# A change to a kernel

A Trainium2 kernel in raw Bass. Each change is traced through the code before it is run; then its result is given, and at the end why.

## The inputs

From the reference program:

~~~python
kernel_name = 'mk_decoder_postln_d1_seqx_r4_565eb8'
~~~

The reference program's inputs, by name, type and shape:

~~~text
x: float32 [8, 512, 256]
ctx_1024: float32 [8, 512, 256]
L0_attn_Wq: float32 [256, 256]
L0_attn_bq: float32 [256]
L0_attn_Wk: float32 [256, 64]
L0_attn_bk: float32 [64]
L0_attn_Wv: float32 [256, 64]
L0_attn_bv: float32 [64]
L0_attn_Wo: float32 [256, 256]
L0_attn_bo: float32 [256]
L0_xattn_W_Q: float32 [16, 256, 64]
L0_xattn_W_K: float32 [16, 256, 64]
L0_xattn_W_V: float32 [16, 256, 64]
L0_xattn_W_O: float32 [16, 64, 256]
L0_xattn_b_Q: float32 [16, 64]
L0_xattn_b_K: float32 [16, 64]
L0_xattn_b_V: float32 [16, 64]
L0_xattn_b_O: float32 [256]
L0_ffn_gate_w: float32 [256, 64]
L0_ffn_shared_gate_w: float32 [256, 1]
L0_ffn_shared_gate_up_w: float32 [256, 1024]
L0_ffn_shared_down_w: float32 [512, 256]
L0_ffn_expert_gate_up_w: float32 [64, 256, 256]
L0_ffn_expert_down_w: float32 [64, 128, 256]
~~~

## The kernel

This version passes the check below. Parts that the changes do not touch are left out, as marked.

~~~python
from contextlib import ExitStack
import concourse.bass as bass
from concourse import mybir
F32 = mybir.dt.float32
F32R = mybir.dt.float32r
BF16 = mybir.dt.bfloat16
U32 = mybir.dt.uint32
ALU = mybir.AluOpType
ACT = mybir.ActivationFunctionType
AX_X = mybir.AxisListType.X
P = 128
B, SEQ, D = 8, 512, 256
TOK = B * SEQ
NT = SEQ // P
DC = D // P
H = 16
UNITS = H // 2
HD1, KV1 = 16, 4
HD2 = 64
STEPS = UNITS * NT
E, TOPK, CAP = 64, 8, 128
FS = 512
FI = 128
ROW = D + E
NROW = TOK + CAP
EPS = 1e-5
# ... lines 27 to 35 stand in the diff
    for m in range(AHEAD):
        order.append(("M", pairs[m]))
        if m % 3 == 1:
            order.append(("V2", m // 3))
        if m == 2 * NT:
            order.append(("NT", 0))
# ... lines 42 to 59 left out
def cross_attention_timeline(engine):
    order = [("Q2", 0)]
    for n in range(STEPS + 3):
        u = n // NT
        for letter in CROSS[engine][n % NT]:
# ... lines 65 to 68 left out
            if letter == "T" and 0 <= n - 2 < STEPS:
                order.append(("T2", n - 2))
            if letter == "K" and 1 <= u < UNITS - 1:
                order.append(("K2", u + 1))
            if letter == "Q" and u < UNITS - 1:
                order.append(("Q2", u + 1))
# ... lines 75 to 82 stand in the diff
def batch_timeline(engine):
    t = self_attention_timeline()
    fill = [("V2", 6), ("V2", 7), ("K2", 0), ("K2", 1)]
    ln1 = [("ln1", 0), ("norm1", 0)]
    t += [("o1", i) for i in range(2)] + (ln1 + fill if engine == "vector" else fill + ln1)
    t += [("x1T", c) for c in range(DC)] + cross_attention_timeline(engine)
# ... lines 89 to 95 stand in the diff
        "o1": ["o1"], "x1T": ["x1T"], "Q2": ["q2"], "K2": ["k2"], "PV2": ["PV2"], "o2": ["o2"], "x2T": ["x2T"],
        "gate": ["gate"], "keys": ["keys"], "down": ["down"]}
def build(nc, x, ctx, Wq1, bq1, Wk1, bk1, Wv1, bv1, Wo1, bo1, WQ, WK, WV, WO, bQ, bK, bV, bO,
          gate_w, sgate_w, sup_w, sdown_w, eup_w, edown_w, out):
    order = batch_timeline("tensor")
    head = head_timeline()
    g_first = {}
    for kind, n in head:
# ... lines 104 to 107 left out
    for kind, n in order:
# ... lines 109 to 113 left out
    for kind, n in order:
        if kind in ("M", "X", "S2", "up"):
# ... lines 116 to 121 left out
    with ExitStack() as stack:
        def sb(name, shape, dt=F32):
            return stack.enter_context(nc.sbuf_tensor(name, shape, dt))
        def psum(name, shape, dt=F32):
            return stack.enter_context(nc.psum_tensor(name, shape, dt))
        def sem(name):
            return stack.enter_context(nc.semaphore(name))
# ... lines 129 to 132 left out
        S = psum("S", [P, 2, 2, 512])
        T = psum("T", [P, 2, 512])
        G = psum("G", [P, 2, 512])
        ident = sb("ident", [P, P])
        identb = sb("identb", [P, P], BF16)
        maskb = sb("maskb", [P, P], BF16)
        wq1 = sb("wq1", [P, DC, H * HD1])
# ... lines 140 to 149 left out
        bq1c = sb("bq1c", [P, DC])
        bk1c = sb("bk1c", [KV1 * HD1, 1])
        bv1r = sb("bv1r", [P, KV1 * HD1])
        bqc = sb("bqc", [P, UNITS])
        bkc = sb("bkc", [P, UNITS])
        bvc = sb("bvc", [P, UNITS])
        bo1r = sb("bo1r", [P, D])
# ... lines 157 to 162 stand in the diff
        xT = sb("xT", [P, DC, SEQ])
        cT = sb("cT", [P, DC, SEQ])
        x1s = sb("x1s", [P, NT, D])
        x2s = sb("x2s", [P, NT, ROW])
        parts = sb("parts", [P, 2, 2, SEQ], F32R)
        k1parts = sb("k1parts", [KV1 * HD1, 2, SEQ], F32R)
        q1st = sb("q1st", [P, 4, SEQ], F32R)
        k1st = sb("k1st", [P, KV1, SEQ], F32R)
        k2z = sb("k2z", [P, 2, 2, 2, SEQ], F32R)
# ... lines 172 to 174 left out
        v1s = sb("v1s", [P, NT, KV1, 32])
        v2s = sb("v2s", [P, NT, H * HD2])
# ... lines 177 to 181 left out
        pT = sb("pT", [P, 2, 2, NT, SEQ])
# ... lines 183 to 197 left out
        keyv = probs[:, 1, 1, 0:NT * E].rearrange("p (t h e) -> p t h e", t=2, h=2)
        top8 = sb("top8", [P, NT, TOPK])
        gtmp = sb("gtmp", [P, NT, 4])
        sig = sb("sig", [P, NT])
        keys = sb("keys", [P, CAP + SEQ // 2])
        found = sb("found", [P, CAP])
# ... lines 204 to 211 stand in the diff
        idx_add = sb("idx_add", [P, EU], U32)
        xg = v2s[:, :, :].rearrange("p a n -> p (a n)")[:, 0:EU * ROW].rearrange("p (s n) -> p s n", s=EU)
        wup = zT[:, :, :].rearrange("p u n -> p (u n)").rearrange("p (s c n) -> p s c n", s=EU, c=DC)
        wdn = pT[:, 1, 0, :, :].rearrange("p a (b n) -> p (a b) n", b=2)
        xgT = pT[:, 1, 1, 0:2, :].rearrange("p a (s n) -> p (a s) n", s=2)
# ... lines 217 to 224 stand in the diff
        w_values = sem("w_values")
        w_cross = sem("w_cross")
        w_ffn = sem("w_ffn")
        passed = sem("passed")
        x_in = sem("x_in")
# ... lines 230 to 235 stand in the diff
        g_done = [sem("g_done0"), sem("g_done1")]
        hi_done = sem("hi_done")
        base1 = sem("base1")
        base2 = sem("base2")
        parts_out = sem("parts_out")
# ... lines 241 to 250 left out
        s_done = [[sem(f"s_done{slot}{bank}") for bank in range(2)] for slot in range(2)]
# ... lines 252 to 255 left out
        pt_ready = sem("pt_ready")
# ... lines 257 to 261 left out
        ln_done = sem("ln_done")
# ... lines 263 to 265 left out
        keyv_done = sem("keyv_done")
# ... lines 267 to 269 left out
        keys_in = sem("keys_in")
        y0_done = sem("y0_done")
        y0_out = sem("y0_out")
        batch_out = sem("batch_out")
# ... lines 274 to 280 stand in the diff
        idx0_done = sem("idx0_done")
        xg_in = [sem(f"xg_in{i}") for i in range(EU)]
        we_in = [sem(f"we_in{i}") for i in range(EU)]
# ... lines 284 to 286 left out
        e_tanh = sem("e_tanh")
        e_act1 = sem("e_act1")
        e_act = sem("e_act")
# ... lines 290 to 297 stand in the diff
        def g_done_count(b, k):
            return 1 + k // 2 + 1 if b is FIRST else 1 + (G0 // 2) + b * (NG // 2) + k // 2 + 1
        def g_written(eng, b, use, n):
            eng.wait_ge(g_ready, g_uses(b, use, n))
        def head_no(b):
            return 0 if b is FIRST else b + 1
        def g_landed(eng, b, use, n):
            g = (g_first if b is FIRST else g_index)[use, n]
            eng.wait_ge(g_done[g % 2], g_done_count(b, g))
        def g_bank(use, n):
            return G[:, g_index[use, n] % 2, :]
        def g_sem(use, n):
            return g_done[g_index[use, n] % 2]
        def s_written(eng, b, kind, n, bank=1):
            eng.wait_ge(s_ready, 2 * (b * NS + s_index[kind, n]) + bank + 1)
        def s_landed(eng, b, *steps):
# ... lines 314 to 317 left out
            for k, count in sorted(need.items()):
                eng.wait_ge(s_done[k][1], 1 + b * (NS // 2) + count)
        def s_slot(kind, n):
            return S[:, s_index[kind, n] % 2, :, :]
        def s_sem(kind, n, bank):
            return s_done[s_index[kind, n] % 2][bank]
        def alone(eng):
# ... lines 325 to 330 stand in the diff
            return b * STEPS + n
        def turn(eng, copy, b, n):
            u, qt = n // NT, n % NT
# ... lines 334 to 337 left out
            copy(pT[:, u % 2, :, 0:nk, qt * P:(qt + 1) * P],
                 T[:, :, 0:nk * P].rearrange("p j (k n) -> p j k n", k=nk)).then_inc(pt_ready, 1)
        block = stack.enter_context(nc.Block())
        @block.sync
        def _(sp):
            for dst, src in (
# ... lines 344 to 350 left out
                sp.dma_start(dst, src, allow_slow_non_contiguous=True).then_inc(w_head, 16)
            def load_inputs(batch):
                sp.dma_start(xs[:], x[batch].rearrange("o (t p) d -> p (o t) d", p=P)).then_inc(x_in, 16)
                sp.dma_start(cs[:], ctx[batch].rearrange("o (t p) d -> p (o t) d", p=P)).then_inc(c_in, 16)
# ... lines 355 to 361 left out
            def spread_parts(b):
                for c in range(DC):
                    g_landed(sp, b, "q1", c)
                    for part in range(2):
                        sp.dma_start(q_parts[part, c * P:(c + 1) * P, :], parts[:, c, part, :].bitcast(F32)).then_inc(parts_out, 16)
                g_landed(sp, b, "k1", 0)
                sp.dma_start(k_parts.rearrange("s r n -> r s n"), k1parts[:].bitcast(F32)).then_inc(kparts_out, 16)
                sp.wait_ge(kparts_out, 16 * (head_no(b) + 1))
                for blk, part in enumerate((0, 0, 1, 1)):
                    sp.dma_start(k1st[blk * HD1:(blk + 1) * HD1, :, :].bitcast(F32),
                                 k_parts[part].rearrange("(h d) n -> d h n", d=HD1)).then_inc(k1_in, 16)
                sp.wait_ge(parts_out, 1 + 64 * (head_no(b) + 1))
# ... lines 374 to 377 left out
                sp.wait_ge(base1, 1 + head_no(b) + 1)
                alone(sp)
            def place_maxima(b, g):
                g_landed(sp, b, "nt", g)
# ... lines 382 to 388 stand in the diff
                load_inputs(bass.ds((b + 1) % B, 1))
                place_maxima(b, 0)
                place_maxima(b, 1)
# ... lines 392 to 398 left out
            def weights(r, first_turn=False):
                for s in range(EU):
# ... lines 401 to 403 left out
                    sp.dma_start(wup[:, s, :, :], eup_w[bass.ds(n, 1)].rearrange("o (c p) n -> p (o c) n", p=P)).then_inc(we_in[s], 16)
                    sp.dma_start(wdn[:, s, :], edown_w[bass.ds(n, 1)].rearrange("o p n -> p (o n)")).then_inc(we_in[s], 16)
            sp.wait_ge(k1_in, 64 * (B + 1))
            for g in range(3):
                sp.wait_ge(q1_in[g], 80 * (2 * B + 1 if g == 0 else B + 1))
# ... lines 409 to 472 stand in the diff
                    g_written(pool, b, "x1T", 1)
                nc.gpsimd.tensor_tensor(x1s[:], xs[:], bo1r[:].rearrange("p (o n) -> p o n", o=1).to_broadcast([P, NT, D]),
                                        ALU.add).then_inc(base1, 1)
            residual1(FIRST)
            pool.wait_ge(w_cross, 16 * W_CROSS)
            nc.gpsimd.tensor_scalar(bqc[:], bqc[:], HD2 ** -0.5, None, ALU.mult).then_inc(wprep, 1)
            nc.gpsimd.tensor_scalar(wq2[:], wq2[:], HD2 ** -0.5, None, ALU.mult).then_inc(wprep, 1)
            for i in range(4):
                pool.dma_start(sums[1][i * 1024:(i + 1) * 1024, :].rearrange("(a p) n -> p a n", p=P),
                               zero[:, 0:D].rearrange("p (o n) -> p o n", o=1).to_broadcast([P, 8, D])).then_inc(zero_out, 16)
            for i in range(2):
                pool.dma_start(sums[i][TOK:NROW, :], zero[:, 0:D]).then_inc(zero_out, 16)
            pool.dma_start(table[TOK:NROW, :], zero[:, 0:ROW]).then_inc(zero_out, 16)
            def inverse_deviation(k):
                pool.wait_ge(ag_done, NT * (k + 1))
                alone(pool)
                nc.gpsimd.tensor_scalar(varps[:], mv[:, :, 1], EPS, None, ALU.add).then_inc(ve_done, 1)
                pool.wait_ge(ve_done, k + 1)
                nc.gpsimd.tensor_tensor(rstd[:], varps[:], minus_half[:], ALU.pow).then_inc(rs_done, 1)
            with pool.Fori(0, B) as b:
                for kind, n in order:
# ... lines 494 to 499 left out
                    elif kind == "ln1":
                        pool.wait_ge(ln_done, (2 * b + 1) * NT)
                        nc.gpsimd.tensor_tensor(x2s[:, :, 0:D], x1s[:], bo2r[:].rearrange("p (o n) -> p o n", o=1).to_broadcast([P, NT, D]),
                                                ALU.add).then_inc(base2, 1)
                    elif kind == "keys":
                        pool.wait_ge(keyv_done, 1 + b + 1)
                        pool.dma_start(table[bass.ds(b * SEQ, SEQ), :].rearrange("(t p) n -> p t n", p=P), x2s[:]).then_inc(table_out, 16)
                    elif kind == "down" and n == 1:
                        pool.wait_ge(y0_done, 2 * (b + 1))
                        pool.dma_start(sums[0][bass.ds(b * SEQ, SEQ), :].rearrange("(t p) n -> p t n", p=P), y0s).then_inc(y0_out, 16)
                        for stored in (table_out, y0_out):
                            pool.wait_ge(stored, 16 * (b + 1))
                        pool.sem_inc(batch_out, 1)
            pool.wait_ge(zero_out, 16 * 7)
            def gather(s):
                alone(pool)
                pool.indirect_dma_start(out=xg[:, s, :], out_offset=None, in_=table,
                                        in_offset=bass.IndirectOffsetOnAxis(ap=idx_gather[:, s:s + 1], axis=0)).then_inc(xg_in[s], 16)
            def add_and_gather(r, first_turn=False, last_turn=False):
                for s in range(EU):
# ... lines 520 to 525 left out
                    pool.indirect_dma_start(out=sums[s % YS], out_offset=bass.IndirectOffsetOnAxis(ap=idx_add[:, s:s + 1], axis=0),
                                            in_=yo[:, s % PU, :], in_offset=None, compute_op=ALU.add).then_inc(y_add[s], 16)
# ... lines 528 to 533 left out
            with pool.Fori(1, TURNS - 1) as r:
                add_and_gather(r)
            add_and_gather(TURNS - 1, last_turn=True)
            with pool.Fori(0, B) as b:
# ... lines 538 to 545 stand in the diff
                g = index[use, n]
                need = {g % 2: g - 2}
                for r in results:
                    need[index[r] % 2] = max(need.get(index[r] % 2, -2), index[r])
                for parity, k in sorted(need.items()):
                    if b is not FIRST or k >= 0:
                        pe.wait_ge(g_done[parity], g_done_count(b, k))
# ... lines 553 to 563 left out
            def scores(b, kind, n, bank):
                k = s_index[kind, n]
                pe.wait_ge(s_done[k % 2][bank], 1 + b * (NS // 2) + k // 2)
                return S[:, k % 2, bank, :]
            def head_part(b, kind, n):
                if kind == "xT":
                    pe.wait_ge(x_in, 16 * (head_no(b) + 1))
                    transposed(b, "xT", n, xs)
                elif kind == "cT":
                    pe.wait_ge(c_in, 16 * (head_no(b) + 1))
                    transposed(b, "cT", n, cs)
                elif kind == "q1":
                    product(bank(b, "q1", n, ("xT", 0), ("xT", 1)), [wq1[:, c, n * P:(n + 1) * P] for c in range(DC)],
                            [xT[:, c, :] for c in range(DC)]).then_inc(g_ready, 1)
                elif kind == "k1":
                    product(bank(b, "k1", 0)[0:KV1 * HD1, :], [wk1[:, c, :] for c in range(DC)],
                            [xT[:, c, :] for c in range(DC)]).then_inc(g_ready, 1)
                elif kind == "v1":
                    dst = bank(b, "v1", 0)
                    for t in range(NT):
                        i = product(dst[:, t * 64:(t + 1) * 64], [xT[:, c, t * P:(t + 1) * P] for c in range(DC)],
                                    [wv1[:, c, :] for c in range(DC)])
                    i.then_inc(g_ready, 1)
            for kind, n in head:
# ... lines 588 to 593 stand in the diff
                        head_part(b, kind, n)
                    elif kind == "V2":
                        t, half = n // 2, n % 2
                        pe.wait_ge(w_values, 16 * DC) if n == 0 else None
                        product(bank(b, "V2", n), [cT[:, c, t * P:(t + 1) * P] for c in range(DC)],
                                [wv2[:, c, half * 512:(half + 1) * 512] for c in range(DC)]).then_inc(g_ready, 1)
# ... lines 600 to 608 left out
                    elif kind == "NT":
# ... lines 610 to 612 left out
                        nc.tensor.transpose(dst[0:4 * NT, 0:P], negmax1[:, n % 2, :, :].rearrange("p h t -> p (h t)"), ident[:]).then_inc(g_ready, 1)
# ... lines 614 to 620 left out
                    elif kind == "PV1":
# ... lines 622 to 625 left out
                        for h in range(4):
                            at = nc.tensor.matmul(T[32 * h:32 * h + 32, g % 2, :], v1s[:, kt, g, :], p1[:, kt, h, :],
# ... lines 628 to 630 left out
                    elif kind == "SM":
                        pe.wait_ge(z_copied, b * KV1 + n + 1)
                        dst = bank(b, "sm", n)
                        for t in range(NT):
                            at = nc.tensor.matmul(dst[:, 4 * t:4 * t + 4], zT[:, n, t * P:(t + 1) * P], sum_rows[:], start=True, stop=True)
                        at.then_inc(g_ready, 1)
                    elif kind == "RS":
                        dst = bank(b, "rs", n, ("sm", n))
                        for t in range(NT):
                            at = nc.tensor.matmul(dst[:, t * P:(t + 1) * P],
# ... lines 641 to 702 left out
                    elif kind == "x2T":
                        pe.wait_ge(ln_done, (2 * b + 2) * NT)
# ... lines 705 to 712 left out
                    elif kind == "keys":
                        pe.wait_ge(keyv_done, 1 + b + 1)
# ... lines 715 to 719 left out
                    elif kind == "up":
                        for j in range(2):
                            product(scores(b, "up", n, j), [supw[:, c, j * FS + n * P:j * FS + (n + 1) * P] for c in range(DC)],
                                    [xT[:, c, :] for c in range(DC)]).then_inc(s_ready, 1)
                    elif kind == "down":
                        s_landed(pe, b, *(("up", f) for f in range(FS // P)))
                        dst = bank(b, "down", n)
                        for t in range(2):
                            tt = 2 * n + t
# ... lines 729 to 736 stand in the diff
                if s >= PU or not first_turn:
                    pe.wait_ge(e_act, r * EU + s + 1 - PU)
                pe.wait_ge(xg_in[s], 16 * (r + 1))
                for c in range(DC):
                    i = nc.tensor.transpose(bank_of(s)[:, c * P:(c + 1) * P], xg[:, s, c * P:(c + 1) * P], ident[:])
                i.then_inc(e_tr, 1)
            def up(r, s):
# ... lines 744 to 750 left out
            def down(r, s, first_turn):
# ... lines 752 to 754 left out
                nc.tensor.matmul(out_of(s)[:, 0:D], act[:, s % PU, :], wdn[:, s % EU, :], start=True, stop=True).then_inc(e_down, 1)
# ... lines 756 to 769 left out
        def _(a):
            def evac(b, use, n, dst, bias=None):
                g_written(a, b, use, n)
                if bias is None:
                    nc.scalar.copy(dst, g_bank(use, n)).then_inc(g_sem(use, n), 1)
                else:
                    nc.scalar.activation(dst, g_bank(use, n), ACT.Identity, bias=bias).then_inc(g_sem(use, n), 1)
            def softmax(b, n):
# ... lines 778 to 781 left out
                for j in range(2):
                    nc.scalar.activation(probs[:, n % 2, j, 0:w], s_slot("S2", n)[:, j, 0:w], ACT.Exp, bias=negmax[:, n % 4, j:j + 1],
                                             accum_out=rowsum[:, n % 4, j:j + 1]).then_inc(s_sem("S2", n, j), 1)
# ... lines 785 to 790 stand in the diff
                (bvc[:], bV.rearrange("(u j) e -> (j e) u", j=2)),
                (bo2r[:], bO.rearrange("(o n) -> o n", o=1).to_broadcast([P, D])),
                (wo2[:], WO.rearrange("(u j) e d -> (j e) u d", j=2)),
            ]
            for w, src in ((wk2, WK), (wq2, WQ)):
# ... lines 796 to 798 left out
            a.wait_ge(id_zero, 2)
            for g in range(4):
                cross_loads.append((wo1[32 * g:32 * g + HD1, :, :],
                                    Wo1[4 * g * HD1:4 * (g + 1) * HD1, :].rearrange("(kv d) n -> d kv n", kv=KV1)))
            assert len(cross_loads) == W_CROSS
            for dst, src in cross_loads:
# ... lines 805 to 827 stand in the diff
                        head_part(b, kind, n)
                    elif kind in ("x1T", "x2T"):
                        evac(b, kind, n, xT[:, n, :])
# ... lines 831 to 835 left out
                    elif kind == "Q2":
                        g_written(a, b, "q2", n)
                        nc.scalar.activation(parts[:, n % 2, 0, :], g_bank("q2", n), ACT.Identity, bias=bqc[:, n:n + 1]).then_inc(hi_done, 1)
                    elif kind == "K2":
# ... lines 840 to 843 left out
                        i.then_inc(hi_done, 1)
                    elif kind == "NT":
# ... lines 846 to 848 left out
                        nc.scalar.copy(negrow[:], g_bank("nt", n)[0:4 * NT, 0:P]).then_inc(g_sem("nt", n), 1)
                    elif kind == "X":
                        g, i = n
                        if n == (0, 0):
                            a.wait_ge(batch_out, 1 + b)
# ... lines 854 to 865 left out
                    elif kind == "gate":
                        a.wait_ge(gmax_done, b + 1)
                        for t in range(NT):
                            nc.scalar.activation(gexp[:, t, :], g_bank("gate", 0)[:, t * (E + 1):t * (E + 1) + E], ACT.Exp,
                                                 bias=gneg[:, t:t + 1], accum_out=gsum[:, t:t + 1])
                        nc.scalar.activation(gtmp[:, :, 0], g_bank("gate", 0)[:, 0:NT * (E + 1)].rearrange("p (t e) -> p t e", t=NT)[:, :, E],
                                             ACT.Tanh, scale=0.5).then_inc(g_sem("gate", 0), 1)
# ... lines 873 to 876 left out
                        a.sem_inc(g_sem("keys", 0), 1)
# ... lines 878 to 898 left out
        def _(v):
            def low_part(b, event, dst, src, bias, hi):
                v.wait_ge(hi_done, hi_first[event] + 1 if b is FIRST else len(hi_first) + b * len(hi_index) + hi_index[event] + 1)
# ... lines 902 to 914 left out
            def statistics(k, tile, half):
                v.wait_ge(res_done, 2 * k + half + 1)
                for t in (2 * half, 2 * half + 1):
                    nc.vector.bn_stats(stats[:, t, :], tile[:, t, 0:D]).then_inc(st_done, 1)
            def aggregate(k):
                v.wait_ge(st_done, NT * (k + 1))
                alone(v)
                for t in range(NT):
                    nc.vector.bn_aggr(mv[:, t, :], stats[:, t, :]).then_inc(ag_done, 1)
            def normalize(k, tile):
                v.wait_ge(rs_done, k + 1)
# ... lines 926 to 945 stand in the diff
                    low_part(b, ("q1", n), parts[:, n, 1, :], g_bank("q1", n), bq1c[:, n:n + 1], parts[:, n, 0, :]).then_inc(g_sem("q1", n), 1)
# ... lines 947 to 952 stand in the diff
                                                    bv1r[:].rearrange("p (h d) -> p h d", h=KV1), ALU.add)
# ... lines 954 to 959 stand in the diff
                        head_part(b, kind, n)
                    elif kind == "V2":
                        if n < NT and n % 2 == 1:
                            g_written(v, b, "V2", n)
                            nc.vector.tensor_copy(v2s[:, n // 2, 512:1024], g_bank("V2", n)).then_inc(g_sem("V2", n), 1)
                    elif kind == "K2":
                        for j in range(2):
                            r = slice(64 * j, 64 * j + 64)
                            i = low_part(b, ("K2", n), k2z[r, j, n % 2, 1, :], g_bank("k2", n)[r, :], bkc[r, n:n + 1],
                                         k2z[r, j, n % 2, 0, :])
                        i.then_inc(g_sem("k2", n), 1)
                    elif kind == "Q2":
# ... lines 972 to 982 stand in the diff
                        for j in range(2):
                            h = 2 * (i % 2) + j
# ... lines 985 to 987 left out
                    elif kind == "SM":
                        g_written(v, b, "sm", n)
                        nc.vector.reciprocal(rsum1[:], g_bank("sm", n)[:, 0:4 * NT]).then_inc(rsum1_done, 1)
# ... lines 991 to 993 left out
                    elif kind == "RS":
                        g_written(v, b, "rs", n)
                        nc.vector.tensor_tensor(zT[:, n, :], g_bank("rs", n), zT[:, n, :], ALU.mult).then_inc(z_divided, 1)
# ... lines 997 to 1004 left out
                    elif kind in ("o1", "o2"):
                        tile = x1s if kind == "o1" else x2s
                        if n == 0:
                            v.wait_ge(*((base1, 1 + b + 1) if kind == "o1" else (base2, b + 1)))
                        g_written(v, b, kind, n)
                        dst = tile[:, 2 * n:2 * n + 2, 0:D]
                        nc.vector.tensor_tensor(dst, g_bank(kind, n).rearrange("p (t n) -> p t n", t=2), dst, ALU.add).then_inc(res_done, 1)
# ... lines 1012 to 1018 left out
                    elif kind == "gate":
# ... lines 1020 to 1025 left out
                        at = [0]
# ... lines 1027 to 1050 left out
                        nc.vector.tensor_scalar(token_key[:], token_key[:], -float(SEQ), None, ALU.add).then_inc(keyv_done, 1)
                        assert at[0] == GS, at
                    elif kind == "up":
                        v.wait_ge(tanh_done, b * (FS // P) + n + 1)
                        nc.vector.scalar_tensor_tensor(out=hid[:, n, :], in0=tnh[:, n % 2, :], scalar=1.0, in1=s_slot("up", n)[:, 0, :],
                                                       op0=ALU.add, op1=ALU.mult).then_inc(gated, 1)
                        v.wait_ge(gated, b * (FS // P) + n + 1)
                        v.sem_inc(s_sem("up", n, 0), 1)
                        nc.vector.scalar_tensor_tensor(out=hid[:, n, :], in0=hid[:, n, :], scalar=0.5, in1=s_slot("up", n)[:, 1, :],
                                                       op0=ALU.mult, op1=ALU.mult).then_inc(s_sem("up", n, 1), 1)
                    elif kind == "down":
                        if n == 0:
                            v.wait_ge(batch_out, 1 + b)
                        g_written(v, b, "down", n)
                        for t in range(2):
                            tt = 2 * n + t
                            i = nc.vector.scalar_tensor_tensor(out=y0s[:, tt, :], in0=g_bank("down", n)[:, t * D:(t + 1) * D],
                                                               scalar=sig[:, tt:tt + 1], in1=x2s[:, tt, 0:D], op0=ALU.mult, op1=ALU.add)
# ... lines 1069 to 1088 stand in the diff
                if s >= PU or not first_turn:
                    v.wait_ge(e_down, r * EU + s + 1 - PU)
                up = S[:, s % PU // 2, s % 2, 256:512]
                nc.vector.scalar_tensor_tensor(out=act[:, s % PU, :], in0=ath[:, s % PU, :], scalar=1.0, in1=up[:, 0:FI],
                                               op0=ALU.add, op1=ALU.mult).then_inc(e_act1, 1)
                v.wait_ge(e_act1, r * EU + s + 1)
                nc.vector.scalar_tensor_tensor(out=act[:, s % PU, :], in0=act[:, s % PU, :], scalar=0.5, in1=up[:, FI:2 * FI],
                                               op0=ALU.mult, op1=ALU.mult).then_inc(e_act, 1)
            def output(r, s, first_turn, last_turn):
# ... lines 1098 to 1104 left out
                nc.vector.tensor_scalar(yo[:, s % PU, :], out_of(s)[:, 0:D], xg[:, slot, bass.ds(n + D, 1)], None,
                                        ALU.mult).then_inc(e_yo, 1)
# ... lines 1107 to 1113 left out
            with v.Fori(1, TURNS - 1) as r:
                experts(r)
            experts(TURNS - 1, last_turn=True)
# ... lines 1117 to 1132 stand in the diff
        "L0_ffn_shared_gate_up_w", "L0_ffn_shared_down_w", "L0_ffn_expert_gate_up_w", "L0_ffn_expert_down_w"]
def kernel(**inputs):
    import numpy as _np
# ... lines 1136 to 1140 left out
    for name in _INS:
        a = _np.ascontiguousarray(inputs[name])
        arrays[f"in_{name}_dram"] = a
        args.append(nc.dram_tensor(f"in_{name}_dram", a.shape, _mybir.dt.from_np(a.dtype), kind="ExternalInput").ap())
# ... lines 1145 to 1148 left out
~~~

## The check

Each version is built for the chip and then run in the instruction-level simulator with its race detector on. The run must end, and the outputs must be finite and agree with the reference within bounds. A version can fail by a data race, a semaphore race, a deadlock, NaN or inf, wrong values, a read of memory that it has not written, or a refusal by the build. The simulator fills memory that was never written with NaN and refuses most reads of bytes that still belong to an earlier tile. The race detector takes semaphore waits and drains, with what follows from them, as order. Queue order serves between TensorE's matmuls and transposes, except in the row-tile case below; on another engine it does not order a compute instruction's write after an earlier compute instruction's read, whatever the distance. It also counts as data races, when nothing orders them, two engines on one PSUM bank and 32-partition quadrant, reads included; two matmuls from different row tiles of one tiling mode into one bank and quadrant; and two Pool instructions in which different Q7 cores both read or both write the same 16 partitions, the cores being counted from each operand's start partition. A wait on an engine's compute instruction covers its earlier compute instructions. Most reads of SBUF or PSUM bytes last written under another tensor's name are refused, padding included.

## Change 1, to the kernel above

~~~diff
--- before.py
+++ after.py
@@ -27,9 +27,11 @@
 MASKED = -1e30
 YS = 2
 EU = 8
+EARLY = 4
 AHEAD = 12
 PU = 4
 TURNS = E // EU
+FB = 4
 def self_attention_timeline():
     pairs = [(g, i) for g in range(KV1) for i in range(2 * NT)]
     order, later = [], []
@@ -75,8 +77,8 @@
             if letter == "V" and u >= 1:
                 order.append(("PV2", u - 1))
             if letter == "p" and n < STEPS:
-                order.append(("pick", n // 2))
-    return order
+                order.append(("pick", EARLY + n // 2))
+    return [event for event in order if event[0] != "pick" or event[1] < CAP // 8]
 def head_timeline():
     return ([("xT", c) for c in range(DC)] + [("q1", c) for c in range(DC)] + [("k1", 0), ("v1", 0)] +
             [("cT", c) for c in range(DC)])
@@ -89,7 +91,8 @@
     t += [("o2", i) for i in range(2)] + [("ln2", 0)]
     head = head_timeline()
     t += head[:3] + [("norm2", 0)] + head[3:] + [("x2T", c) for c in range(DC)]
-    t += [("gate", 0), ("up", 0), ("up", 1), ("keys", 0), ("up", 2), ("up", 3)] + [("down", i) for i in range(2)]
+    t += [("gate", 0), ("up", 0), ("up", 1), ("keys", 0), ("pick", 0), ("up", 2), ("pick", 1), ("up", 3), ("pick", 2)]
+    t += [("down", 0), ("pick", 3), ("down", 1)]
     return t
 USES = {"xT": ["xT"], "q1": ["q1"], "k1": ["k1"], "v1": ["v1"], "cT": ["cT"], "V2": ["V2"], "NT": ["nt"],
         "SM": ["sm"], "RS": ["rs"],
@@ -157,6 +160,7 @@
         bo2r = sb("bo2r", [P, D])
         token_key = sb("token_key", [P, NT])
         slot_no = sb("slot_no", [P, 1])
+        turned = sb("turned", [P, P])
         sum_rows = sb("sum_rows", [P, 4])
         xs = sb("xs", [P, NT, D])
         cs = sb("cs", [P, NT, D])
@@ -204,8 +208,8 @@
         hid = pT[:, 0, 0, :, :]
         tnh = pT[:, 0, 1, 0:2, :]
         y0s = pT[:, 0, 1, 2:4, :].rearrange("p a (b n) -> p (a b) n", b=2)
-        both = pT[0:E, 0, 1, 1, 0:2 * CAP]
-        first = pT[0:E, 0, 1, 2, 0:CAP]
+        found_rows = pT[:, 0, 1, 1, 0:P]
+        first = pT[:, 0, 1, 2, 0:E]
         idxf = pT[:, 0, 1, 3, 0:2 * E].rearrange("p (a e) -> p a e", a=2)
         idx = sb("idx", [P, E], U32)
         idx_gather = sb("idx_gather", [P, EU], U32)
@@ -217,8 +221,8 @@
         act = pT[:, 1, 1, 2, :].rearrange("p (s n) -> p s n", s=PU)
         ath = probs[:, 0, 0, :].rearrange("p (s n) -> p s n", s=PU)
         yo = xT[:, :, :].rearrange("p c (b n) -> p (c b) n", b=2)
-        fin = [xs[:], x1s[:]]
-        fin1 = [cs[:], x2s[:, :, 0:D]]
+        fin = [pT[:, 0, i // 2, i % 2 * 2:i % 2 * 2 + 2, :].rearrange("p a (b n) -> p (a b) n", b=2) for i in range(FB)]
+        fin1 = [pT[:, 1, i // 2, i % 2 * 2:i % 2 * 2 + 2, :].rearrange("p a (b n) -> p (a b) n", b=2) for i in range(FB)]
         zero = sb("zero", [P, SEQ])
         zero_row = zero[0:1, :].rearrange("p (o n) -> p o n", o=1).to_broadcast([1, 4, SEQ])
         w_head = sem("w_head")
@@ -230,6 +234,8 @@
         c_in = sem("c_in")
         consts = sem("consts")
         id_zero = sem("id_zero")
+        id_done = sem("id_done")
+        v1_done = sem("v1_done")
         ones_done = sem("ones_done")
         wprep = sem("wprep")
         g_ready = sem("g_ready")
@@ -274,7 +280,8 @@
         zero_out = sem("zero_out")
         pick = sem("pick")
         kept = sem("kept")
-        moved = sem("moved")
+        found_copied = sem("found_copied")
+        found_turned = sem("found_turned")
         first_done = sem("first_done")
         firstT = sem("firstT")
         idx_step = sem("idx_step")
@@ -290,8 +297,8 @@
         e_down = sem("e_down")
         e_yo = sem("e_yo")
         y_add = [sem(f"y_add{i}") for i in range(EU)]
-        f_in = [sem(f"f_in{i}") for i in range(2)]
-        f_out = [sem(f"f_out{i}") for i in range(2)]
+        f_in = [sem(f"f_in{i}") for i in range(FB)]
+        f_out = [sem(f"f_out{i}") for i in range(FB)]
         FIRST = None
         def g_uses(b, use, n):
             return g_first[use, n] + 1 if b is FIRST else G0 + b * NG + g_index[use, n] + 1
@@ -325,6 +332,7 @@
             eng.sem_inc(passed, 1)
         def out_of(s):
             return [T, G][s % PU // 2][:, s % 2, :]
+        CONSTS = 14
         W_CROSS = 13
         ROUND_STEPS = 2 * CAP // 8
         def step_no(b, n):
@@ -382,7 +390,7 @@
                 sp.dma_start(q_slots[g % 3][KQ - 1:KQ, :, :].bitcast(F32),
                              negrow[:].bitcast(F32)).then_inc(nm_in[g % 3], 16)
             load_inputs(slice(0, 1))
-            sp.wait_ge(consts, 14)
+            sp.wait_ge(consts, CONSTS)
             sp.wait_ge(ones_done, 4)
             spread_parts(FIRST)
             with sp.Fori(0, B) as b:
@@ -409,64 +417,65 @@
             g_landed(sp, B - 1, "down", 1)
             sp.wait_ge(batch_out, 1 + B)
             weights(0, first_turn=True)
-            sp.wait_ge(pick, (B + 1) * ROUND_STEPS)
-            for half in range(2):
-                sp.dma_start(both[:, half * CAP:(half + 1) * CAP], found[half * E:(half + 1) * E, :]).then_inc(moved, 16)
             with sp.Fori(1, TURNS) as r:
                 weights(r)
             for s in range(EU):
                 sp.wait_ge(y_add[s], 16 * TURNS)
-            def load_sums(k, half):
-                rows = bass.ds((2 * k + half) * SEQ, SEQ)
+            def load_sums(k, part):
+                rows = bass.ds((FB * k + part) * SEQ, SEQ)
                 for dst, src in ((fin, sums[0]), (fin1, sums[1])):
-                    sp.dma_start(dst[half], src[rows, :].rearrange("(t p) n -> p t n", p=P)).then_inc(f_in[half], 16)
-            for half in range(2):
-                load_sums(0, half)
+                    sp.dma_start(dst[part], src[rows, :].rearrange("(t p) n -> p t n", p=P)).then_inc(f_in[part], 16)
+            for part in range(FB):
+                load_sums(0, part)
             def store_pair(k):
-                for half in range(2):
-                    sp.wait_ge(ln_done, NT * (2 * B + 2 * k + half + 1))
-                    sp.dma_start(out[bass.ds(2 * k + half, 1)].rearrange("o (t p) d -> p (o t) d", p=P), fin[half]).then_inc(f_out[half], 16)
-            with sp.Fori(0, B // 2 - 1) as k:
+                for part in range(FB):
+                    sp.wait_ge(ln_done, NT * (2 * B + FB * k + part + 1))
+                    sp.dma_start(out[bass.ds(FB * k + part, 1)].rearrange("o (t p) d -> p (o t) d", p=P), fin[part]).then_inc(f_out[part], 16)
+            with sp.Fori(0, B // FB - 1) as k:
                 store_pair(k)
-                for half in range(2):
-                    sp.wait_ge(f_out[half], 16 * (k + 1))
-                    load_sums(k + 1, half)
-            store_pair(B // 2 - 1)
-            for half in range(2):
-                sp.wait_ge(f_out[half], 16 * (B // 2))
-        start_at_1 = [base1, *g_done, *s_done[0], *s_done[1], pt_ready, parts_out, batch_out, keyv_done, keys_in, kept]
+                for part in range(FB):
+                    sp.wait_ge(f_out[part], 16 * (k + 1))
+                    load_sums(k + 1, part)
+            store_pair(B // FB - 1)
+            for part in range(FB):
+                sp.wait_ge(f_out[part], 16 * (B // FB))
+        start_at_1 = [base1, *g_done, *s_done[0], *s_done[1], pt_ready, parts_out, batch_out, keyv_done, keys_in, kept, pick]
         @block.gpsimd
         def _(pool):
             for counted in start_at_1:
                 pool.sem_inc(counted, 1)
+            nc.gpsimd.memset(ident[:], 0.0).then_inc(id_zero, 1)
+            pool.wait_ge(id_zero, 1)
+            nc.gpsimd.affine_select(out=ident[:], in_=ident[:], compare_op=ALU.not_equal, fill=1.0, base=0,
+                                    pattern=[[-1, P]], channel_multiplier=1).then_inc(id_done, 1)
             nc.gpsimd.memset(wo1[:], 0.0).then_inc(id_zero, 1)
-            nc.gpsimd.memset(ident[:], 0.0).then_inc(id_zero, 1)
+            nc.gpsimd.memset(v1s[:], 0.0).then_inc(id_zero, 1)
+            pool.wait_ge(id_zero, 3)
+            nc.gpsimd.memset(v1s[:, :, :, HD1:HD1 + 1], 1.0).then_inc(v1_done, 1)
+            pool.wait_ge(w_head, 16 * 7)
+            nc.gpsimd.tensor_scalar(wq1[:], wq1[:], HD1 ** -0.5, None, ALU.mult).then_inc(wprep, 1)
+            nc.gpsimd.tensor_scalar(bq1c[:], bq1c[:], HD1 ** -0.5, None, ALU.mult).then_inc(wprep, 1)
+            nc.gpsimd.memset(zero[:], 0.0).then_inc(consts, 1)
+            nc.gpsimd.memset(k2z[:].bitcast(F32), 0.0).then_inc(consts, 1)
             nc.gpsimd.memset(maskb[:], 0.0).then_inc(consts, 1)
-            nc.gpsimd.memset(zero[:], 0.0).then_inc(consts, 1)
             nc.gpsimd.memset(minus_half[:], -0.5).then_inc(consts, 1)
-            pool.wait_ge(consts, 3)
             nc.gpsimd.memset(sum_rows[:], 0.0).then_inc(consts, 1)
-            nc.gpsimd.memset(k2z[:].bitcast(F32), 0.0).then_inc(consts, 1)
-            nc.gpsimd.memset(v1s[:], 0.0).then_inc(consts, 1)
             nc.gpsimd.memset(keys[:], 0.0).then_inc(consts, 1)
-            pool.wait_ge(consts, 7)
-            nc.gpsimd.memset(v1s[:, :, :, HD1:HD1 + 1], 1.0).then_inc(consts, 1)
+            nc.gpsimd.memset(found[:], 0.0).then_inc(consts, 1)
+            nc.gpsimd.memset(turned[:], 0.0).then_inc(consts, 1)
+            pool.wait_ge(consts, 8)
             nc.gpsimd.affine_select(out=sum_rows[:], in_=sum_rows[:], compare_op=ALU.not_equal, fill=1.0, base=-HD1,
                                     pattern=[[-32, 4]], channel_multiplier=1).then_inc(consts, 1)
+            nc.gpsimd.affine_select(out=turned[:], in_=turned[:], compare_op=ALU.not_equal, fill=1.0, base=1 - P,
+                                    pattern=[[1, P]], channel_multiplier=1).then_inc(consts, 1)
             nc.gpsimd.iota(token_key[:], pattern=[[-P, NT]], base=TOK, channel_multiplier=-1,
                            allow_small_or_imprecise_dtypes=True).then_inc(consts, 1)
             nc.gpsimd.iota(slot_no[:], pattern=[[0, 1]], base=0, channel_multiplier=1,
                            allow_small_or_imprecise_dtypes=True).then_inc(consts, 1)
-            pool.wait_ge(id_zero, 2)
-            nc.gpsimd.affine_select(out=ident[:], in_=ident[:], compare_op=ALU.not_equal, fill=1.0, base=0,
-                                    pattern=[[-1, P]], channel_multiplier=1).then_inc(consts, 1)
             nc.gpsimd.affine_select(out=maskb[:], in_=maskb[:], compare_op=ALU.is_ge, fill=MASKED, base=0,
                                     pattern=[[-1, P]], channel_multiplier=1).then_inc(consts, 1)
-            pool.wait_ge(consts, 13)
+            pool.wait_ge(id_done, 1)
             nc.gpsimd.tensor_copy(identb[:], ident[:]).then_inc(consts, 1)
-            pool.wait_ge(w_head, 16 * 7)
-            nc.gpsimd.tensor_scalar(wq1[:], wq1[:], HD1 ** -0.5, None, ALU.mult).then_inc(wprep, 1)
-            nc.gpsimd.tensor_scalar(bq1c[:], bq1c[:], HD1 ** -0.5, None, ALU.mult).then_inc(wprep, 1)
             def residual1(b):
                 pool.wait_ge(x_in, 16 * (head_no(b) + 1))
                 if b is not FIRST:
@@ -538,8 +547,7 @@
                 inverse_deviation(2 * B + b)
         @block.tensor
         def _(pe):
-            pe.wait_ge(consts, 14)
-            pe.wait_ge(ones_done, 4)
+            pe.wait_ge(id_done, 1)
             pe.wait_ge(wprep, 2)
             def bank(b, use, n, *results):
                 index = g_first if b is FIRST else g_index
@@ -588,6 +596,8 @@
                 head_part(FIRST, kind, n)
             for c in range(DC):
                 g_landed(pe, FIRST, "cT", c)
+            pe.wait_ge(consts, CONSTS)
+            pe.wait_ge(ones_done, 4)
             with pe.Fori(0, B) as b:
                 for kind, n in order:
                     if (kind, n) in head:
@@ -729,8 +739,10 @@
                             i = product(dst[:, t * D:(t + 1) * D], [hid[:, f, tt * P:(tt + 1) * P] for f in range(FS // P)],
                                         [sdownw[:, f, :] for f in range(FS // P)])
                         i.then_inc(g_ready, 1)
-            pe.wait_ge(pick, (B + 2) * ROUND_STEPS)
-            nc.tensor.transpose(T[:, 0, 0:E], first, ident[0:E, 0:E]).then_inc(firstT, 1)
+            pe.wait_ge(pick, 1 + B * ROUND_STEPS + 2 * (CAP // 8 - EARLY))
+            nc.tensor.transpose(T[:, 0, 0:P], found[:], ident[:]).then_inc(firstT, 1)
+            pe.wait_ge(found_copied, 1)
+            nc.tensor.matmul(T[:, 1, 0:E], turned[:], found_rows[:, E:2 * E], start=True, stop=True).then_inc(found_turned, 1)
             def bank_of(s):
                 return S[:, s % PU // 2, s % 2, :]
             def tokens(r, s, first_turn):
@@ -785,6 +797,22 @@
             for c in range(DC):
                 a.dma_start(wv2[:, c, :].rearrange("p (h e) -> p h e", h=H),
                             WV[:, c * P:(c + 1) * P, :].rearrange("h p e -> p h e"), allow_slow_non_contiguous=True).then_inc(w_values, 16)
+            a.wait_ge(ones_done, 4)
+            a.wait_ge(wprep, 2)
+            def head_part(b, kind, n):
+                if kind == "xT":
+                    evac(b, kind, n, xT[:, n, :])
+                elif kind == "cT":
+                    evac(b, kind, n, cT[:, n, :])
+                elif kind == "q1":
+                    g_written(a, b, "q1", n)
+                    a.wait_ge(parts_out, 1 + 64 * head_no(b))
+                    nc.scalar.activation(parts[:, n, 0, :], g_bank("q1", n), ACT.Identity, bias=bq1c[:, n:n + 1]).then_inc(hi_done, 1)
+                elif kind == "k1":
+                    g_written(a, b, "k1", 0)
+                    nc.scalar.activation(k1parts[:, 0, :], g_bank("k1", 0)[0:64, :], ACT.Identity, bias=bk1c[:]).then_inc(hi_done, 1)
+            for kind, n in head:
+                head_part(FIRST, kind, n)
             cross_loads = [
                 (bkc[:], bK.rearrange("(u j) e -> (j e) u", j=2)),
                 (bqc[:], bQ.rearrange("(u j) e -> (j e) u", j=2)),
@@ -805,23 +833,7 @@
                 a.dma_start(dst, src, allow_slow_non_contiguous=True).then_inc(w_cross, 16)
             for dst, src in ((gw[:, :, 0:E], gate_w), (gw[:, :, E:E + 1], sgate_w), (supw[:], sup_w), (sdownw[:], sdown_w)):
                 a.dma_start(dst, src.rearrange("(c p) n -> p c n", p=P), allow_slow_non_contiguous=True).then_inc(w_ffn, 16)
-            a.wait_ge(consts, 14)
-            a.wait_ge(ones_done, 4)
-            a.wait_ge(wprep, 2)
-            def head_part(b, kind, n):
-                if kind == "xT":
-                    evac(b, kind, n, xT[:, n, :])
-                elif kind == "cT":
-                    evac(b, kind, n, cT[:, n, :])
-                elif kind == "q1":
-                    g_written(a, b, "q1", n)
-                    a.wait_ge(parts_out, 1 + 64 * head_no(b))
-                    nc.scalar.activation(parts[:, n, 0, :], g_bank("q1", n), ACT.Identity, bias=bq1c[:, n:n + 1]).then_inc(hi_done, 1)
-                elif kind == "k1":
-                    g_written(a, b, "k1", 0)
-                    nc.scalar.activation(k1parts[:, 0, :], g_bank("k1", 0)[0:64, :], ACT.Identity, bias=bk1c[:]).then_inc(hi_done, 1)
-            for kind, n in head:
-                head_part(FIRST, kind, n)
+            a.wait_ge(consts, CONSTS)
             with a.Fori(0, B) as b:
                 for kind, n in batch_timeline("scalar"):
                     if (kind, n) in head:
@@ -926,20 +938,19 @@
                 for t in range(NT):
                     nc.vector.tensor_scalar(tile[:, t, 0:D], tile[:, t, 0:D], mv[:, t, 0:1], rstd[:, t:t + 1],
                                             ALU.subtract, ALU.mult).then_inc(ln_done, 1)
-            def search(src, dst, r, at):
-                if r >= 1:
-                    v.wait_ge(pick, at + 2 * r)
+            def search(b, r):
+                at = 1 + b * ROUND_STEPS + 2 * (r - EARLY if r >= EARLY else CAP // 8 - EARLY + r)
+                v.wait_ge(pick, at)
                 alone(v)
-                nc.vector.max(dst[:, 8 * r:8 * r + 8], src).then_inc(pick, 1)
-                v.wait_ge(pick, at + 2 * r + 1)
+                nc.vector.max(found[:, 8 * r:8 * r + 8], keys[:]).then_inc(pick, 1)
+                v.wait_ge(pick, at + 1)
                 alone(v)
-                nc.vector.match_replace(src, dst[:, 8 * r:8 * r + 8], src, 0.0).then_inc(pick, 1)
+                nc.vector.match_replace(keys[:], found[:, 8 * r:8 * r + 8], keys[:], 0.0).then_inc(pick, 1)
             nc.vector.memset(q1st[:].bitcast(F32), 0.0).then_inc(ones_done, 1)
             nc.vector.memset(parts[:].bitcast(F32), 0.0).then_inc(ones_done, 1)
             nc.vector.memset(k1st[KQ - 1:, :, :].bitcast(F32), 0.0).then_inc(ones_done, 1)
             v.wait_ge(ones_done, 3)
             nc.vector.memset(k1st[KQ - 1:KQ, :, :].bitcast(F32), 1.0).then_inc(ones_done, 1)
-            v.wait_ge(consts, 14)
             v.wait_ge(wprep, 2)
             def head_part(b, kind, n):
                 if kind == "q1":
@@ -947,6 +958,8 @@
                 elif kind == "k1":
                     low_part(b, ("k1", 0), k1parts[:, 1, :], g_bank("k1", 0)[0:64, :], bk1c[:], k1parts[:, 0, :]).then_inc(g_sem("k1", 0), 1)
                 elif kind == "v1":
+                    if b is FIRST:
+                        v.wait_ge(v1_done, 1)
                     g_written(v, b, "v1", 0)
                     for t in range(NT):
                         i = nc.vector.tensor_tensor(v1s[:, t, :, 0:HD1], g_bank("v1", 0)[:, t * 64:(t + 1) * 64].rearrange("p (h d) -> p h d", h=KV1),
@@ -954,6 +967,7 @@
                     i.then_inc(g_sem("v1", 0), 1)
             for kind, n in head:
                 head_part(FIRST, kind, n)
+            v.wait_ge(consts, CONSTS)
             with v.Fori(0, B) as b:
                 for kind, n in batch_timeline("vector"):
                     if (kind, n) in head:
@@ -972,11 +986,11 @@
                         low_part(b, ("Q2", n), parts[:, n % 2, 1, :], g_bank("q2", n), bqc[:, n:n + 1], parts[:, n % 2, 0, :]).then_inc(g_sem("q2", n), 1)
                     elif kind == "pick":
                         if n == 0:
-                            v.wait_ge(keys_in, 1 + b)
-                            v.wait_ge(kept, 1 + b)
-                        search(keys[:], found, n, b * ROUND_STEPS)
+                            v.wait_ge(keys_in, 1 + b + 1)
+                            v.wait_ge(kept, 1 + b + 1)
+                        search(b, n)
                         if n == CAP // 8 - 1:
-                            v.wait_ge(pick, (b + 1) * ROUND_STEPS)
+                            v.wait_ge(pick, 1 + b * ROUND_STEPS + 2 * (CAP // 8 - EARLY))
                             nc.vector.tensor_copy(keys[:, 0:CAP], found[:]).then_inc(kept, 1)
                     elif kind == "M":
                         g, i = n
@@ -1069,20 +1083,19 @@
                         i.then_inc(y0_done, 1)
                         v.wait_ge(y0_done, 2 * b + n + 1)
                         v.sem_inc(g_sem("down", n), 1)
-            def search_all(src, dst, at):
-                for r in range(CAP // 8):
-                    search(src, dst, r, at)
-            v.wait_ge(keys_in, 1 + B)
-            v.wait_ge(kept, 1 + B)
-            search_all(keys[:], found, B * ROUND_STEPS)
-            v.wait_ge(moved, 32)
-            search_all(both, first, (B + 1) * ROUND_STEPS)
+            for r in range(EARLY, CAP // 8):
+                search(B, r)
             v.wait_ge(firstT, 1)
-            nc.vector.tensor_scalar(idxf[:, 0, :], T[:, 0, 0:E], 0.0, slot_no[:], ALU.is_equal, ALU.mult).then_inc(idx_step, 1)
-            nc.vector.tensor_scalar(idxf[:, 1, :], T[:, 0, 0:E], -1.0, float(TOK), ALU.mult, ALU.add).then_inc(idx_step, 1)
-            v.wait_ge(idx_step, 2)
+            nc.vector.tensor_copy(found_rows, T[:, 0, 0:P]).then_inc(found_copied, 1)
+            v.wait_ge(found_copied, 1)
+            v.wait_ge(found_turned, 1)
+            nc.vector.tensor_tensor(first, T[:, 1, 0:E], found_rows[:, 0:E], ALU.max).then_inc(idx_step, 1)
+            v.wait_ge(idx_step, 1)
+            nc.vector.tensor_scalar(idxf[:, 0, :], first, 0.0, slot_no[:], ALU.is_equal, ALU.mult).then_inc(idx_step, 1)
+            nc.vector.tensor_scalar(idxf[:, 1, :], first, -1.0, float(TOK), ALU.mult, ALU.add).then_inc(idx_step, 1)
+            v.wait_ge(idx_step, 3)
             nc.vector.tensor_tensor(idx[:], idxf[:, 0, :], idxf[:, 1, :], ALU.add).then_inc(idx_step, 1)
-            v.wait_ge(idx_step, 3)
+            v.wait_ge(idx_step, 4)
             nc.vector.tensor_copy(idx_gather[:], idx[:, 0:EU]).then_inc(idx0_done, 1)
             def hidden(r, s, first_turn):
                 v.wait_ge(e_tanh, r * EU + s + 1)
@@ -1117,16 +1130,16 @@
             output(TURNS, -2, False, True)
             hidden(TURNS, -1, False)
             output(TURNS, -1, False, True)
-            with v.Fori(0, B // 2) as k:
-                for half in range(2):
-                    v.wait_ge(f_in[half], 32 * (k + 1))
+            with v.Fori(0, B // FB) as k:
+                for part in range(FB):
+                    v.wait_ge(f_in[part], 32 * (k + 1))
                     for t in range(2):
-                        part = slice(2 * t, 2 * t + 2)
-                        nc.vector.tensor_tensor(fin[half][:, part, :], fin[half][:, part, :], fin1[half][:, part, :],
+                        rows = slice(2 * t, 2 * t + 2)
+                        nc.vector.tensor_tensor(fin[part][:, rows, :], fin[part][:, rows, :], fin1[part][:, rows, :],
                                                 ALU.add).then_inc(res_done, 1)
-                        statistics(2 * B + 2 * k + half, fin[half], t)
-                    aggregate(2 * B + 2 * k + half)
-                    normalize(2 * B + 2 * k + half, fin[half])
+                        statistics(2 * B + FB * k + part, fin[part], t)
+                    aggregate(2 * B + FB * k + part)
+                    normalize(2 * B + FB * k + part, fin[part])
 _INS = ["x", "ctx_1024", "L0_attn_Wq", "L0_attn_bq", "L0_attn_Wk", "L0_attn_bk", "L0_attn_Wv", "L0_attn_bv",
         "L0_attn_Wo", "L0_attn_bo", "L0_xattn_W_Q", "L0_xattn_W_K", "L0_xattn_W_V", "L0_xattn_W_O",
         "L0_xattn_b_Q", "L0_xattn_b_K", "L0_xattn_b_V", "L0_xattn_b_O", "L0_ffn_gate_w", "L0_ffn_shared_gate_w",
~~~

### Trace

1. Hunks in order.
- Constants `EARLY = 4`, `FB = 4`. Cross-attention picks become `EARLY + n // 2`, filtered below `CAP // 8` = 16. Picks 0..3 move among `up`/`down` of the batch tail.
- New SBUF `turned` [128,128]. `both` is dropped; `found_rows` = `pT[:,0,1,1,0:128]`; `first` = `pT[:,0,1,2,0:64]`; `idxf` is unchanged at `pT[:,0,1,3,...]`.
- `fin`/`fin1` move from `xs`/`x1s`/`cs`/`x2s` to four pieces each of `pT`.
- Semaphores `id_done`, `v1_done`, `found_copied`, `found_turned` are added, `moved` is removed, `f_in`/`f_out` become four each.
- SP: the `pick` wait and the two `moved` DMAs go; the final loop runs in groups of four.
- Pool: setup is reordered, `found` and `turned` are initialised, `pick` starts at 1.
- PE: starts on `id_done`, waits `consts` later, then transposes `found` and multiplies by `turned`.
- Scalar: the head runs before `cross_loads`.
- Vector: new `search(b, r)`, a new index computation, a final loop over `FB` parts.

2. Does `consts` reach 14? The increments are zero, k2z, maskb, minus_half, sum_rows, keys, found, turned (8), then sum_rows select, turned select, token_key, slot_no, maskb select, identb (14). The mid wait `pool.wait_ge(consts, 8)` matches the eight memsets. The count agrees.

3. `id_zero` order: ident is 1, wo1 is 2, v1s is 3. The Pool wait for 1 precedes the other two memsets, so only ident can meet it. Scalar's `a.wait_ge(id_zero, 2)` guards the `wo1` DMA writes; reaching 2 means the wo1 memset, since a wait on an engine's compute instruction covers its earlier compute instructions. `v1_done` follows `id_zero` 3, and Vector waits it before writing `v1s` in the first head.

4. Early start: PE needs `ident` (`id_done`) and weights (`wprep` 2, after `w_head` 112). Scalar's first head waits `ones_done` 4, so `parts` is already zeroed. Vector's head uses only biases behind `w_head`. Scalar's cross loads now follow its head, and Pool waits `w_cross` only after `wprep`, so no cycle forms there. SP waits for `CONSTS`, which Pool reaches without Scalar.

5. Pick counting, with `ROUND_STEPS` = 32. Batch 0, r=4: at = 1, satisfied by the initial increment; after max and replace, 3. r=15: at = 1+22 = 23, ending at 25. The copy waits `1 + 2*12` = 25. r=0: at = 1+24 = 25; r=3: 31, ending at 33 = 1+32. Batch 1, r=4 starts at 33. After the loop `search(B, 4)` waits 257 and r=15 ends at 281; PE waits `1 + 8*32 + 24` = 281. All agree.

6. Does `found` hold defined data in batch 0? Picks 4..15 write columns 32..127; columns 0..31 come from the `found` memset, and Vector waits `CONSTS` before the loop. The copy to `keys[:, 0:CAP]` raises `kept` to 2 in batch 0. Pick 0 then waits `keys_in` and `kept` at 2; the latter is already met. The line that increments `keys_in` is left out; the old loop-end wait `1 + B` implies one increment per batch, and the new wait asks for the one from the same batch's `keys`, placed just earlier in every timeline. No cycle is visible.

7. The merge: `turned` selects p + i − 127 = 0, an antidiagonal. The product gives `found_rows[127-m, E+n]`. The maximum of one descending list with the other reversed is the top 128 of the union, so the arithmetic is sound. `tensor_tensor` takes one PSUM and one SBUF operand, which the Trainium skill's PSUM page permits (at most one tensor input from PSUM). The transpose output is 128 fp32 in T bank 0, the product 64 fp32 in bank 1; PE waits `found_copied` before the product.

8. What do the new scratch writes overlay? `found_rows` sits in `tnh[:,1]`. The last writer is Scalar's tanh for up 3, waited through `tanh_done`; the last reader is Vector's own stt, waited through `gated`. That region is ordered.

9. `first` is `pT[:,0,1,2,0:64]` and `idxf` is `pT[:,0,1,3,0:128]`. Both lie inside `y0s = pT[:, 0, 1, 2:4, :]`. Who reads `y0s` last? Pool's DMA in the last batch:
`pool.dma_start(sums[0][...], y0s).then_inc(y0_out, 16)`, issued after `y0_done` 16. Its end is announced by the Pool's wait on `y0_out` and `pool.sem_inc(batch_out, 1)`, which brings `batch_out` to 1+B = 9.

10. Does Vector learn of 9? In the loop it waits `batch_out` at `1 + b`, at most 8, which covers batch 6's store only. After the loop the printed code is contiguous: twelve `search` calls waiting only `pick`, with `alone(v)`, whose whole body is `eng.sem_inc(passed, 1)`; then `firstT`, `found_copied`, `found_turned`, then the write of `first`. None waits `batch_out` or `y0_out`.

11. Is there an indirect path? `firstT` and `found_turned` come from PE, which after `down` waits only `pick` and `found_copied`, both Vector's own. PE's earlier waits cannot cover the store: it is issued only after Vector's last `y0_done`, after which PE has no other wait. SP does wait `batch_out` 9 before `weights(0)`, but Vector no longer hears from SP there. The removed chain was exactly that: SP waited `batch_out`, then issued the `moved` DMAs, and `v.wait_ge(moved, 32)` preceded every write of `first`. The DMA page's rule is that the full completion semaphore tells when a transfer is finished; no such wait reaches Vector. The twelve searches make late arrival unlikely in time, but give no order.

12. Consequence: the write by `tensor_tensor(first, ...)`, and then those into `idxf`, conflict with the DMA's read of the same bytes on all 128 partitions with nothing ordering them.

13. Remaining places: the final `fin` loads follow `y_add` 16*TURNS for every slot, so expert reads of `wdn`, `act` and `xgT` are over. B // FB = 2 groups; SP stores on `ln_done` `NT*(2B + 4k + part + 1)`, matching Vector's `2*B + FB*k + part`. Pool's `inverse_deviation(2*B + b)` runs the same sequence. `turned` adds 512 bytes per partition; the space total cannot be formed.

14. Weighing: counts, constants and merge arithmetic hold. The unordered write into `y0s` is present on every schedule by the detector's notion of order, and comes before the expert phase. A data race is the forecast.

Verdict before the run: it fails with a data race (chance of passing: 8 in 100).

### Result

The version failed with a data race.

~~~text
RaceCondition: Single-core race (core 0)
WRITE(pT) without proper synchronization with prior op READ(pT) that updates y0_out to 128, but this WRITE only waited on y0_out >= 112. The prior op is SDMA packets on SWDGE queue 0 (qPoolDynamic) engines 0,1,2,3,4,5,6,7,8,9,10,11,12,13,14,15 (#22 on engine 0).
Prior Instruction I-523 :  PL DMACopy out=[dt.float32@sum_0_set:R[Pool_tmp_521][[256, 128], [32768, 4], [1, 256]], R64[Pool_bcreg1_lo:Pool_bcreg1_hi]] in=[dt.float32@pT_set+3072:[[8192, 128], [256, 4], [1, 256]], R64[Pool_bcreg1_lo:Pool_bcreg1_hi]] queue=qPoolDynamic mode=Copy oob_is_err=True cce_op=AluOpType.bypass single_packet=False ant_dge_precooked=False  update:S[y0_out]+=16
Current Instruction I-5249 : DVE TensorTensor wait:S[found_turned]>=1 out=[dt.float32@pT_set+3072:[[8192, 128], [1, 64]]] in=[dt.float32@T_set+512:[[1024, 128], [1, 64]], dt.float32@pT_set+2560:[[8192, 128], [1, 64]]] op=AluOpType.max  update:S[idx_step]++1
~~~

## Trying a fix

Step 10 found this fault: I-5249 is the `tensor_tensor` into `first`, and I-523 is the last store of `y0s`, which brings `y0_out` to 128. Vector's last wait on `batch_out` covers only 112. The repair must supply `batch_out` at `1 + B` before that write.

~~~diff
--- before.py
+++ after.py
@@ -1086,4 +1086,5 @@
             for r in range(EARLY, CAP // 8):
                 search(B, r)
+            v.wait_ge(batch_out, 1 + B)
             v.wait_ge(firstT, 1)
             nc.vector.tensor_copy(found_rows, T[:, 0, 0:P]).then_inc(found_copied, 1)
~~~

Pool raises `batch_out` to 9 only after its wait for `y0_out` at 128, so the new wait orders the last store before the writes of `first` and `idxf`. Pool needs nothing from Vector beyond the batch loop to reach 9, so no cycle arises and no count changes. The remaining risk is a second fault in the reordered setup, the merge or the `pT` pieces of the final loop, or a space overrun, which the first message hid. Chance of passing: 85 in 100.

The patched version passed the check.

The run confirms that the added wait cures the race, and that no second fault lay behind it in the check; the patched version was not run on a chip. A space overrun was not among the faults that the first message could hide, because the failing version had already been built and was running. Nor was `batch_out` the only means of repair: a wait on Vector for `y0_out` at 128 at the same place would also order the pair. The change is kept whole. The twelve searches after the loop may still overlap the last store; only what follows them on Vector is held back. The wait stands before the copy into `found_rows`, slightly earlier than the write of `first` needs. The printed code shows no other place to mend.

## Why change 1 failed

The deciding rule is on the Trainium skill's DMA page: the full completion semaphore shows that a DMA is done, so an engine that overwrites the DMA's source needs that fact, directly or passed on. Before the change SP ran `sp.wait_ge(batch_out, 1 + B)` before the `both` DMAs, and `v.wait_ge(moved, 32)` handed it to Vector. On a chip nothing orders the pair in the failing version; whether the searches always outlast the store is not run.

The trace in hindsight. The forecast was right, and by the true cause. Steps 9 to 11 decided it, and they hold. Step 6 rests on the left-out line that increments `keys_in`, as it says. The failing run stopped before the merge of step 7 and the `FB` loop of step 13 could be judged; the patched version keeps both and passed.

To carry over. When a change deletes a wait or a hop between engines, list what it also proved to the waiting engine. Then check each buffer that this engine writes next against any DMA, other engine or (off TensorE) earlier compute instruction of its own that may still read or write those bytes, and each buffer that it reads next against any that may still write them; in PSUM, check each access also against any other engine's on the same bank and 32-partition quadrant, reads included.
